# A change to a kernel

A Trainium2 kernel in raw Bass. Each change is traced through the code before it is run; then its result is given, and at the end why.

## The inputs

From the reference program:

~~~python
kernel_name = 'mk_recurrent_d1_jaxref_r4_5720d6'
~~~

The reference program's inputs, by name, type and shape:

~~~text
L0_attn_x: float32 [2, 2048, 256]
L0_attn_Ws: float32 [16, 256]
L0_attn_bs: float32 [16]
L0_attn_Wi: float32 [16, 256]
L0_attn_bi: float32 [16]
L0_attn_Wo: float32 [256, 16]
L0_attn_bo: float32 [256]
L0_attn_Wg: float32 [256, 256]
L0_attn_bg: float32 [256]
L0_attn_ln_w: float32 [256]
L0_attn_ln_b: float32 [256]
L0_attn_A: float32 [16, 16]
L0_ffn_input_ids: int32 [2, 128]
L0_ffn_gate_w: float32 [16, 256]
L0_ffn_gate_b: float32 [16]
L0_ffn_w13: float32 [16, 256, 256]
L0_ffn_w2: float32 [16, 256, 128]
L0_ffn_w13_s: float32 [256, 256]
L0_ffn_w2_s: float32 [256, 128]
~~~

## The kernel

This version passes the check below. Parts that the changes do not touch are left out, as marked.

~~~python
import concourse.bass as bass
from concourse import mybir
from contextlib import ExitStack
import numpy as np
PHASE_TILES = (12, 8, 12)
GROUP_TILES = (4, 4, 4, 8, 4, 4, 4)
# ... lines 7 to 15 stand in the diff
                        h_states):
    f32, f16, bf16, i32, u32 = (mybir.dt.float32, mybir.dt.float16, mybir.dt.bfloat16, mybir.dt.int32,
                                mybir.dt.uint32)
    ALU, ACT, AX = mybir.AluOpType, mybir.ActivationFunctionType, mybir.AxisListType
    P = 128
    T, D = x.shape
    KD = D // P
    NT = T // P
    E = router_wt.shape[2]
    N = rec_at.shape[0]
    F = w2t.shape[0]
    TOPK = 4
    ROUTE_SCALE = 2.5
    EPS = 1e-5
    BT = 4
    NB = NT // BT
    BW = BT * P
    G = P // N
    L = 16
    C = BW // L
    SEQS = 2
    XS, WS = 16.0, 64.0
    DESCALE = 1.0 / (XS * WS)
    GT = 2 * BT
    NG = NT // GT
# ... lines 41 to 52 stand in the diff
    GRP_STEPS = [sum(5 + 2 * n for n in GROUP_TILES[:g]) for g in range(NGRP)]
    FIRST_GROUPS = [g for g in range(NGRP) if GRP0[g] < TILE0[1]]
# ... lines 55 to 66 stand in the diff
    STAGES = 4
    SPLIT3 = ((0, 0), (0, 1), (1, 0))
    SLOTS = 3
    ORDER_E = (E, *range(E))
    RS = 2 * E
    NHALF = NT // 2
    HK = 3 * N + 3
    PASSES = T // SEQS // L - 1
    WARM = 10
    STEPS = (WARM, L)
    VL = 8
    ROOT_GUESS, ROOT_STEPS = float(0x5F3759DF), 3
    SCALE_STEPS = 6 + 3 * ROOT_STEPS
    X_RING, XN_RING = 4, 6
    XB_RING, YS_RING, AHEAD = 6, 5, 5
    XB_SHIFT = 2
    FT = 2
    NU = NT // FT
    FIN_RING = 3
    XF_RING = 2
    XM_RING = 2
    NORM_AT = {0: 4, 1: 5, 2: 6, 4: 7}
    LOW_AT = {0: 3, 1: 4, 2: 5, 3: 6, 5: 7}
# ... lines 90 to 96 stand in the diff
    ctx = ExitStack()
    with ctx:
        def sb(name, shape, dt=f32):
            return ctx.enter_context(nc.sbuf_tensor(name, shape, dt))
        def sem(name):
            return ctx.enter_context(nc.semaphore(name))
        w_all = sb("w_all", [P, E, WE], f16)
        w_shared = sb("w_shared", [P, WE], f16)
        mix_sb = sb("mix_sb", [P, NT, D])
        sh_hT = sb("sh_hT", [P, 2, T], f16)
        xn_parts = sb("xn_parts", [P, XN_RING, BT, 2, D], f16)
        fin_flat = xn_parts[:, :, :, :, :].rearrange("p r b i d -> p (r b i d)").bitcast(f32)
        fin_y = fin_flat[:, 0:FIN_RING * FT * TOPK * D].rearrange("p (r n k d) -> p r n k d", r=FIN_RING, n=FT, k=TOPK)
        fin_sum = fin_y[:, :, :, 0, :]
        x_ring = sb("x_ring", [P, X_RING, BT, D])
        x_flat = x_ring[:, :, :, :].rearrange("p r b d -> p (r b d)")
        H_rows = x_flat[:, 0:T // 2].bitcast(f16)
        r_at = G * D
        u_sb = x_flat[:, r_at:r_at + BW].rearrange("p (c j) -> p c j", j=L)
        H = [x_flat[:, r_at + (1 + i) * BW:r_at + (2 + i) * BW].rearrange("p (c j) -> p c j", j=L) for i in range(2)]
        H_p = x_flat[:, r_at + 3 * BW:r_at + 4 * BW].bitcast(f16).rearrange("p (i c j) -> p i c j", i=2, j=L)
        u_tok = x_flat[:, r_at + BW:r_at + 2 * BW].rearrange("p (i g n) -> p i g n", i=BT, g=G)
        x_m = x_flat[:, r_at:r_at + XM_RING * FT * D].rearrange("p (r n d) -> p r n d", r=XM_RING, n=FT)
        f_at = r_at + XM_RING * FT * D
        x_fin = x_flat[:, f_at:f_at + XF_RING * FT * D].rearrange("p (r n d) -> p r n d", r=XF_RING, n=FT)
        PW = 2 * 2 * D
        xn_f = sb("xn_f", [P, 2, BT, D])
        xn_flat = xn_f[:, :, :, :].rearrange("p r b d -> p (r b d)")
        xg_T = xn_flat[:, 0:PW].bitcast(f16).rearrange("p (s w) -> p s w", s=2)
        silu_sb = xn_flat[:, PW:PW + 4 * F].rearrange("p (s b f) -> p s b f", s=2, b=2)
        h_sb = xn_flat[:, PW + 4 * F:PW + 8 * F].rearrange("p (s b f) -> p s b f", s=2, b=2)
        y_ring = sb("y_ring", [P, YS_RING, 2, D])
        xT_at = [mix_sb[:, (b + 1) * BT:(b + 2) * BT, :].rearrange("p n d -> p (n d)") for b in range(NB - 1)]
        xT_at.append(y_ring[:, :, :, :].rearrange("p r b d -> p (r b d)")[:, 0:BT * D])
        xT = [v.bitcast(f16).rearrange("p (i k t) -> p i k t", i=2, k=KD) for v in xT_at]
        w_stage = sb("w_stage", [P, STAGES, WH])
        st_flat = w_stage[:, :, :].rearrange("p s w -> p (s w)")
        x_blk = st_flat[:, 0:XB_RING * PW // 2].bitcast(f16).rearrange("p (r b w) -> p r b w", r=XB_RING, b=2)
        sh_silu = sb("sh_silu", [P, BW])
        sh_h = sb("sh_h", [P, BW])
        h_parts = sh_h[:, :].bitcast(f16).rearrange("p (s b i f) -> p s b i f", s=2, b=2, i=2)
        hT_sb = sh_silu[:, :].bitcast(f16).rearrange("p (s b i f) -> p s b i f", s=2, b=2, i=2)
        scratch, at = mix_sb[:, NT - 6:NT, :].rearrange("p n d -> p (n d)"), [0]
# ... lines 140 to 150 left out
        lnb_rep = scratch_of(KD * P, "p (k m) -> p k m", k=KD)
        gate_b = scratch_of(D)
        stats = sb("stats", [P, NT, 6])
        mean_var = sb("mean_var", [P, NT, 2])
        var2 = sb("var2", [P, 2, NT])
        rstd2 = sb("rstd2", [P, 2, NT])
        newton = sb("newton", [P, 2, NT])
        xs_scale, xs_bias = sb("xs_scale", [P, NT]), sb("xs_bias", [P, NT])
        q_bias, z_ratio = sb("q_bias", [P, NT]), sb("z_ratio", [P, NT])
        ident_f, ident_h = sb("ident_f", [P, P]), sb("ident_h", [P, P], f16)
        shift_f = sb("shift_f", [P, P])
        before_h, ones_h = sb("before_h", [P, P], f16), sb("ones_h", [P, P], f16)
        ones_col = sb("ones_col", [P, 1])
        zero_h = sb("zero_h", [P, 2 * D], f16)
        zero_e = sb("zero_e", [P, E])
        lnw_sb, lnb_sb = sb("lnw_sb", [P, KD]), sb("lnb_sb", [P, KD])
        router_f, rs_p = sb("router_f", [P, KD, E]), sb("rs_p", [P, 2, KD, RS], f16)
        router_bias = sb("router_bias", [P, E])
        gate_p = sb("gate_p", [P, 2, KD, D], f16)
        gate_bias = sb("gate_bias", [P, D])
        sbias, state_bias = sb("sbias", [P, 2]), sb("state_bias", [P, 1])
        rec_bd = sb("rec_bd", [P, P])
        bias_in, bias_f = sb("bias_in", [1, D]), sb("bias_f", [1, D])
        bias_part = sb("bias_part", [1, 3, D], f16)
        outw_f, outw_c, outw_rows = sb("outw_f", [P, D]), sb("outw_c", [P, D], f16), sb("outw_rows", [P, D], f16)
        silu_first = sb("silu_first", [P, 1])
        start = [sb(f"start{i}", [P, C]) for i in range(2)]
        scan_pre = sb("scan_pre", [P, 2, C])
        differ, differ_max, flag = sb("differ", [P, C]), sb("differ_max", [P, 1]), sb("flag", [1, 1], i32)
        scores = sb("scores", [P, NT, E])
        biased = sb("biased", [P, GT, E])
        top8, idx8 = sb("top8", [P, GT, 8]), sb("idx8", [P, GT, 8], u32)
        idx_h = sb("idx_h", [P, GT, TOPK], f16)
        iota_e, open_row = sb("iota_e", [P, E], f16), sb("open_row", [P, E])
        place = sb("place", [P, 2])
        chosen = sb("chosen", [P, NT, TOPK, E], f16)
        chosen_2 = sb("chosen_2", [P, GT, 2, E], f16)
        chosen_any = sb("chosen_any", [P, NT, E], f16)
        NREG = 3 + len(LAST_GROUPS)
        count_i, pages_i = sb("count_i", [P, 2, E], i32), sb("pages_i", [P, 2, E], i32)
        page_end = sb("page_end", [P, NREG, E])
        new_pages = [sb(f"new_pages{i}", [P, 2, E]) for i in range(2 + len(LAST_GROUPS))]
# ... lines 193 to 199 stand in the diff
        passed, passed_n = sb("passed", [P, NREG, E]), sb("passed_n", [P, 1])
        passed_h = sb("passed_h", [P, 1], f16)
        experts_i = sb("experts_i", [1, P], i32)
        slot_e, slot_jump = sb("slot_e", [P, GT, E]), sb("slot_jump", [P, 2, GT, E])
# ... lines 204 to 210 stand in the diff
        GATES = [GATE, bank[3]]
        RANK_BANK = [bank[3], bank[1], bank[7]]
        RANK_SETS = 3
        AT_COUNT, AT_EXPERTS = 192, 256
        EXPERT_BANK = [bank[3], bank[7], bank[7]]
        GU, HT, YP, SP = [bank[2], bank[3]], bank[4], bank[5], [bank[6], bank[7]]
        x_view = x.rearrange("(n p) d -> p n d", p=P)
        o_view = out.rearrange("(n p) d -> p n d", p=P)
        xs_view = x_slots.rearrange("(b p) w -> p b w", p=P)
        ys_view = y_slots.rearrange("(b p) d -> p b d", p=P)
        def routed(n, part, tiles=1):
            at_ = n % NHALF * RS
            v = ROUTE[n // NHALF][:, at_:at_ + tiles * RS].rearrange("p (n e) -> p n e", e=RS)
            return v[:, :, part * E:(part + 1) * E]
        SCAN = bank[6]
        def scan_cols(j):
            return SCAN[:, j * C:(j + 1) * C]
        def scan_count(p, i):
            return p * WARM + i + p
        def scan_at(p, i):
            return i + (L - WARM) * (1 - p)
        def rank_cols(g):
            first = 0 if g == SECOND_GROUP else (g - (SECOND_GROUP + 1) * (g > SECOND_GROUP)) * BT * E
            return RANK_BANK[phase_of_group[g]][:, first:first + GROUP_TILES[g] * E]
        def count_cols(i):
            first = AT_COUNT + max(i - 2, 0) * E
            return RANK_BANK[min(i, 2)][:, first:first + E]
        def expert_cols(t):
            first = KNOWN[t - 1] if t else 0
            return EXPERT_BANK[t][0:1, AT_EXPERTS:AT_EXPERTS + KNOWN[t] - first]
        x_in = [sem(f"x_in{i}") for i in range(X_RING)]
        router_in, rb_in, lnw_in, lnb_in = sem("router_in"), sem("rb_in"), sem("lnw_in"), sem("lnb_in")
        sb_in, ib_in, rec_in = sem("sb_in"), sem("ib_in"), sem("rec_in")
        gate_in, state_in, input_in = sem("gate_in"), sem("state_in"), sem("input_in")
        gb_in, ob_in, br_in = sem("gb_in"), sem("ob_in"), sem("bias_rows_in")
        outw_in, h_stored, h_placed = sem("outw_in"), sem("h_stored"), sem("h_placed")
        w_in = [sem(f"w_in{i}") for i in range(STAGES)]
        filled = [sem(f"filled{s}") for s in range(NPHASE)]
        x_slotted = [sem(f"x_slotted{b}") for b in range(NB)]
        xb_in = [sem(f"x_block_in{i}") for i in range(XB_RING)]
        y_out = [sem(f"y_out{i}") for i in range(YS_RING)]
        y_in = [[sem(f"y_in{i}_{k}") for k in range(TOPK)] for i in range(FIN_RING)]
# ... lines 253 to 256 left out
        zeroed, diagonal, shifted = sem("zeroed"), sem("diagonal"), sem("shifted")
        ones_set, before_set, iota_set = sem("ones_set"), sem("before_set"), sem("iota_set")
        h_ones = sem("h_ones")
        router_split, bn_done, bn_agg, scale_step, ratio_step = (sem("router_split"), sem("bn_done"), sem("bn_agg"),
                                                                 sem("scale_step"), sem("ratio_step"))
        x_lo, xT_lo, choose_step, any_done, page_step, slot_step = (
            sem("x_lo"), sem("xT_lo"), sem("choose_step"), sem("any_done"), sem("page_step"), sem("slot_step"))
        slots_made, passed_step, passed_int, experts_step = (sem("slots_made"), sem("passed_step"), sem("passed_int"),
                                                             sem("experts_step"))
        w_lo, sh_hidden, sh_lo, gate_pre = sem("w_lo"), sem("sh_hidden"), sem("sh_lo"), sem("gate_pre")
        gate_w_step, gate_b_step, state_step, state_b_step = (sem("gate_w_step"), sem("gate_b_step"), sem("state_step"),
                                                              sem("state_b_step"))
        out_b_step, outw_step, weights_step = sem("out_b_step"), sem("outw_step"), sem("weights_step")
        scan_added = sem("scan_added")
        u_scaled, scan_carry, flag_step, h_lo_state = (sem("u_scaled"), sem("scan_carry"), sem("flag_step"),
                                                       sem("h_lo_state"))
        q_low_done = sem("q_low_done")
        pair_hidden, pair_lo, pair_hT = sem("pair_hidden"), sem("pair_lo"), sem("pair_hT")
        mix_gated, mix_done, combined, product, summed = (sem("mix_gated"), sem("mix_done"), sem("combined"),
                                                          sem("product"), sem("summed"))
        x_normed, x_hi, xT_hi, scored = sem("x_normed"), sem("x_hi"), sem("xT_hi"), sem("scored")
        w_hi, sh_silu_done, sh_hi, gate_done = sem("w_hi"), sem("sh_silu_done"), sem("sh_hi"), sem("gate_done")
        u_made, tanh_done, h_hi_state = sem("u_made"), sem("tanh_done"), sem("h_hi_state")
        pair_xT, pair_silu, pair_hi, pair_y = sem("pair_xT"), sem("pair_silu"), sem("pair_hi"), sem("pair_y")
        q_done, silu_done = sem("q_done"), sem("silu_done")
        x_t, logits, ranked, counted, experts_mm = (sem("x_t"), sem("logits"), sem("ranked"), sem("counted"),
                                                    sem("experts_mm"))
        sh_up_g, sh_up_u, gate_mm, u_t = sem("sh_up_g"), sem("sh_up_u"), sem("gate_mm"), sem("u_t")
        state_b_mm, gate_b_mm = sem("state_b_mm"), sem("gate_b_mm")
        scan_mm, flag_mm, mix_mm, sh_down = sem("scan_mm"), sem("flag_mm"), sem("mix_mm"), sem("sh_down")
        pair_t, pair_gu, pair_ht, pair_down = sem("pair_t"), sem("pair_gu"), sem("pair_ht"), sem("pair_down")
        fb_sum, fb_state, fb_next, fb_copied, fb_end_act, fb_end_dve = (
            sem(f"fb_{k}") for k in ("sum", "state", "next", "copied", "end_act", "end_dve"))
        def take(eng, s):
            eng.wait_ge(s, 1)
            eng.sem_inc(s, -1)
        def differs(eng):
            eng.wait_ge(flag_step, 3)
            return eng.value_load(flag[0:1, 0:1], min_val=0, max_val=P * C)
        U_SLOT = 4
        SILU, PRODUCT, ADD, STORE = 6, 7, 8, 11
        SCAN0 = [6, 24]
# ... lines 299 to 313 stand in the diff
            for p in range(2):
                at_ = slot - SCAN0[p]
                if 0 <= at_ < STEPS[p] // 2 * 3 and at_ % 3 < 2:
                    return p, at_ // 3 * 2 + at_ % 3
            return None
        def unit_place(slot, offset):
            return UNIT_SLOT.get(slot - offset)
        def in_tail(c, offset):
            return c >= len(UNIT_PAIR) or SLOTS * UNIT_PAIR[c] + offset >= SLOTS * (NPAIR + 2)
        def tile_order(c):
            if c < NU - 1:
                return [(k, j) for k in range(TOPK) for j in range(FT)]
            return [(k, j) for j in range(FT) for k in range(TOPK)]
        def xb_at(n):
            return (n + XB_SHIFT) % XB_RING
        def under(n):
            first, width = xb_at(n) * PW // 2, PW // 2
            stages = range(first // WH, (first + width - 1) // WH + 1)
            return [max(w for w in range(E + 1) if w % STAGES == i) for i in stages]
        def y_landed(n):
            return 16 * (n // YS_RING + 1)
        block = ctx.enter_context(nc.Block())
        @block.sync
        def _(eng):
            def load_x(b):
                if b >= X_RING:
                    eng.wait_ge(x_normed, b - X_RING + 1)
                eng.dma_start(x_ring[:, b % X_RING, :, :], x_view[:, b * BT:(b + 1) * BT, :]).then_inc(x_in[b % X_RING], 16)
            def load_weights(n):
                e_idx, i = ORDER_E[n], n % STAGES
                if n >= STAGES:
                    eng.wait_ge(w_lo, n - STAGES + 1)
                eng.dma_start(w_stage[:, i, 0:WG], w13t[:, e_idx, :]).then_inc(w_in[i], 16)
                eng.dma_start(w_stage[:, i, WG:WH], w2t[:, e_idx, :]).then_inc(w_in[i], 16)
            def fill(s, first, end):
                rows = x_slots[first * P:end * P, :].rearrange("(p b) w -> p b w", p=P)
                eng.dma_start(rows, zero_h[:, None, :].to_broadcast([P, end - first, 2 * D])).then_inc(filled[s], 16)
            EARLY = (2, 5)
            def fill_piece(i):
                fill(1 if i < FILLED_AHEAD[1] else 2, *FILL_PIECES[i])
            for b in range(X_RING):
                load_x(b)
            load_weights(0)
            eng.wait_ge(zeroed, 1)
            fill(0, 0, E)
            eng.wait_ge(zeroed, 5)
            for g in range(G):
                eng.dma_start(rec_bd[g * N:(g + 1) * N, g * N:(g + 1) * N], rec_at).then_inc(rec_in, 16)
            for n in range(1, STAGES):
                load_weights(n)
            for b in range(X_RING, NB):
                load_x(b)
                if b == X_RING + 1:
                    for i in range(EARLY[0]):
                        fill_piece(i)
            for i in range(EARLY[0], EARLY[1]):
                fill_piece(i)
            for n in range(STAGES, E + 1):
                load_weights(n)
                if STAGES < n <= STAGES + len(FILL_PIECES) - EARLY[1]:
                    fill_piece(EARLY[1] + n - STAGES - 1)
            def load_blocks(n):
                b = PAIRS[n]
                if n < XB_RING:
                    eng.wait_ge(w_lo, max(under(n)) + 1)
                if n >= XB_RING:
                    eng.wait_ge(pair_t, n - XB_RING + 1)
# ... lines 381 to 389 stand in the diff
            def store_y(n):
                b = PAIRS[n]
                eng.wait_ge(pair_y, n + 1)
                eng.dma_start(ys_view[:, b:b + 2, :], y_ring[:, n % YS_RING, :, :]).then_inc(y_out[n % YS_RING], 16)
            def load_x_again(c):
                r = c % XF_RING
                if c >= XF_RING:
                    eng.wait_ge(summed, c - XF_RING + 1)
                eng.dma_start(x_fin[:, r, :, :], x_view[:, c * FT:(c + 1) * FT, :]).then_inc(xf_in[r], 16)
            def load_x_quiet(c):
                r = c % XM_RING
                if c == 0:
                    eng.wait_ge(h_lo_state, 1)
                if c >= XM_RING:
                    eng.wait_ge(mix_done, c - XM_RING + 1)
                eng.dma_start(x_m[:, r, :, :], x_view[:, c * FT:(c + 1) * FT, :]).then_inc(xm_in[r], 16)
            def store_states():
                eng.wait_ge(h_hi_state, 1)
                eng.wait_ge(h_lo_state, 1)
                eng.dma_start(h_states, H_p[:, :, :, :].rearrange("p i c j -> p (i c j)")).then_inc(h_stored, 16)
            def place_states():
                eng.wait_ge(h_stored, 16)
                eng.wait_ge(h_ones, 1)
                for row, i in enumerate((0, 1, 0)):
                    eng.dma_start(H_rows[row * N:(row + 1) * N, :].rearrange("n (g c) -> n g c", g=G),
                                  h_states.rearrange("(g n) (i c) -> i n g c", g=G, i=2)[i]).then_inc(h_placed, 16)
            def store_out(c):
                eng.wait_ge(summed, c + 1)
                eng.dma_start(o_view[:, c * FT:(c + 1) * FT, :], mix_sb[:, c * FT:(c + 1) * FT, :]).then_inc(stored, 16)
            def beside(slot):
                if slot == PARTS + 1:
                    store_states()
                if slot == STATES_SLOT:
                    place_states()
                if (c := mix_place(slot, -8)) is not None:
                    load_x_quiet(c)
                if (c := unit_place(slot, -6)) is not None:
                    load_x_again(c)
                if (c := unit_place(slot, STORE)) is not None:
                    store_out(c)
            for n in range(AHEAD):
                load_blocks(n)
# ... lines 432 to 440 left out
            for c in range(len(UNIT_PAIR), NU):
# ... lines 442 to 444 left out
            for j in range(FT):
                n = (NU - 1) * FT + j
                eng.wait_ge(summed, NU + j)
                eng.dma_start(o_view[:, n, :], mix_sb[:, n, :]).then_inc(stored, 16)
            eng.wait_ge(stored, 16 * (NU - 1 + FT))
        @block.gpsimd
        def _(eng):
# ... lines 452 to 459 left out
            eng.iota(place[:, :], pattern=[[KNOWN[1], 2]], base=E, channel_multiplier=1,
# ... lines 461 to 492 left out
            def beside_scatter(i):
                if HEAD_FREE <= i < HEAD_SCATTERS:
                    head_step(int((i - HEAD_FREE) / PER_HEAD_STEP))
                elif i >= HEAD_SCATTERS:
                    half_pair(SCATTER_HALF + int((i - HEAD_SCATTERS) / PER_HALF_SCATTER))
            def beside_gather(i):
                h = GATHER_HALF + int(i / PER_HALF_GATHER)
                if h <= 2 * NPAIR:
                    half_pair(h)
            def slot_x(s):
                for n in range(TILE0[s], TILE0[s] + PHASE_TILES[s]):
                    if n in GRP0:
                        eng.wait_ge(slots_made, GRP0.index(n) + 1)
                    if n == TILE0[s]:
                        eng.wait_ge(filled[s], 16 * max(1, FILLED_AHEAD[s] - FILLED_AHEAD[max(s - 1, 0)]))
                    b = n // BT
                    for k in range(TOPK):
                        beside_scatter(n * TOPK + k)
                        eng.indirect_dma_start(
                            out=x_slots,
                            out_offset=bass.IndirectOffsetOnAxis(ap=slot_u[:, n * TOPK + k:n * TOPK + k + 1], axis=0),
                            in_=xn_parts[:, b % XN_RING, n % BT, :, :].rearrange("p i d -> p (i d)"),
                            in_offset=None).then_inc(x_slotted[b], 16)
            def gather_y(c):
                r = c % FIN_RING
                if c == 0 or READY_PAIR[c] > READY_PAIR[c - 1]:
                    for n in range(READY_PAIR[c] - YS_RING, READY_PAIR[c]):
                        eng.wait_ge(y_out[n % YS_RING], y_landed(n))
                if c == 0:
                    for b in range(NB):
                        eng.wait_ge(x_slotted[b], 16 * TOPK * BT)
                if c >= FIN_RING:
                    eng.wait_ge(product, c - FIN_RING + 1)
                for i, (k, j) in enumerate(tile_order(c)):
                    n = c * FT + j
                    beside_gather(c * FT * TOPK + i)
                    eng.indirect_dma_start(
                        out=fin_y[:, r, j, k, :], out_offset=None, in_=y_slots[0:2 * READY_PAIR[c] * P, :],
                        in_offset=bass.IndirectOffsetOnAxis(ap=slot_u[:, n * TOPK + k:n * TOPK + k + 1], axis=0))\
                        .then_inc(y_last if c == NU - 1 and j == 0 else y_in[r][k], 16)
# ... lines 533 to 537 left out
            for c in range(NU):
                gather_y(c)
        @block.tensor
        def _(eng):
# ... lines 542 to 546 left out
            def x_transpose_part(b, part):
                s, made, taken = b % XN_RING, (x_hi, x_lo)[part], (xT_hi, xT_lo)[part]
                eng.wait_ge(made, b + 1)
                if b == NB - 1 and part == 1:
                    eng.wait_ge(slots_made, SECOND_GROUP + 1)
                    eng.wait_ge(page_step, PAGE0[SECOND_GROUP] + 17)
                if b:
                    eng.wait_ge(taken, b)
                transposed(part, lambda j: xn_parts[:, s, j % BT, part, (j // BT) * P:(j // BT + 1) * P], 2 * BT, x_t)
# ... lines 556 to 558 left out
            def route_batch(b):
# ... lines 560 to 564 left out
                for i in range(BT):
                    n = b * BT + i
# ... lines 567 to 571 left out
            def rank(g):
# ... lines 573 to 575 left out
                if g == SECOND_GROUP:
                    eng.wait_ge(xT_lo, NB - 1)
                if g == LAST_GROUPS[0]:
                    eng.wait_ge(u_made, 1)
                elif g in LAST_GROUPS:
                    eng.wait_ge(slots_made, g)
                    eng.wait_ge(page_step, PAGE0[g])
# ... lines 583 to 585 left out
                for n in range(t0) if g < SECOND_GROUP else ():
# ... lines 587 to 593 left out
            def count(i):
                first, last = ((0, TILE0[1] - 1) if i == 0 else
                               (GRP0[SECOND_GROUP + i - 1], GRP0[SECOND_GROUP + i - 1] + GROUP_TILES[SECOND_GROUP + i - 1] - 1))
                for n in range(first, last + 1):
                    mm = eng.matmul(count_cols(i), ones_h[:, :], chosen_any[:, n, :], start=n == first, stop=n == last)
                mm.then_inc(counted, 1)
            def experts(t):
                first = KNOWN[t - 1] if t else 0
                at_ = first if t < 2 else 0
                eng.wait_ge(passed_step, 3 * t + 3)
                if t == 1:
                    eng.wait_ge(slots_made, LAST_GROUPS[0] + 1)
                    eng.wait_ge(page_step, PAGE0[LAST_GROUPS[1]])
                if t == 2:
                    eng.wait_ge(slots_made, NGRP)
                eng.matmul(expert_cols(t), passed_h[:, :], ident_h[:, at_:at_ + KNOWN[t] - first], start=True,
# ... lines 610 to 668 left out
            for b in range(NB):
# ... lines 670 to 672 left out
                if b == SECOND_AT:
                    rank(SECOND_GROUP)
# ... lines 675 to 683 left out
            def load_experts(b0):
                t = min(t for t in range(NPHASE) if b0 < E + KNOWN[t])
                eng.wait_ge(experts_step, t + 1)
                at_ = b0 - E
                values = nc.values_load_multi_w_load_instructions(
                    expert_of[0:1, at_:at_ + VL], engines=[eng.engine], min_val=0, max_val=E - 1,
# ... lines 690 to 692 left out
            def weights_of(b, first, end):
                if b < E:
                    return w_all[:, b, first:end]
                return w_all[:, bass.ds(expert_value[b], 1), first:end]
# ... lines 697 to 743 left out
            def u_transpose():
# ... lines 745 to 747 left out
                for i in range(BT):
# ... lines 749 to 795 left out
            def shared_down(c):
                if c == 0:
                    eng.wait_ge(slots_made, NGRP)
                    eng.wait_ge(page_step, PAGE0[LAST_GROUPS[-1]] + 8)
# ... lines 800 to 810 left out
            def beside(slot):
                if slot == 1:
                    u_transpose()
                if slot in RANK_SLOT:
                    rank(RANK_SLOT[slot])
                    count(RANK_SLOT[slot] - SECOND_GROUP + 1)
# ... lines 817 to 848 left out
            for c in range(len(UNIT_PAIR), NU):
                shared_down(c)
        @block.vector
        def _(eng):
            def norm_stats(b):
                eng.wait_ge(x_in[b % X_RING], 16 * (b // X_RING + 1))
                for n in range(b * BT, (b + 1) * BT):
                    eng.bn_stats(stats[:, n, :], x_ring[:, b % X_RING, n % BT, :]).then_inc(bn_done, 1)
                for n in range(b * BT, (b + 1) * BT):
                    eng.wait_ge(bn_done, n + 1)
                    eng.bn_aggr(mean_var[:, n, :], stats[:, n, :]).then_inc(bn_agg, 1)
            def norm_scale(g):
# ... lines 861 to 866 left out
                eng.tensor_scalar(t.bitcast(i32), var2[:, :, r].bitcast(i32), 1, None,
                                  ALU.arith_shift_right).then_inc(scale_step, 1)
                eng.wait_ge(scale_step, base + 3)
                eng.tensor_scalar(y.bitcast(i32), t.bitcast(i32), -1.0, ROOT_GUESS, ALU.mult, ALU.add).then_inc(scale_step, 1)
# ... lines 871 to 899 left out
            def choose_scores(g):
                nt, at_ = GROUP_TILES[g], GRP_STEPS[g]
                r = slice(GRP0[g], GRP0[g] + nt)
                eng.wait_ge(scored, (GRP0[g] + nt - 1) // BT + 1)
# ... lines 904 to 941 left out
            def pages_first():
# ... lines 943 to 951 left out
                eng.tensor_tensor_scan(end, f, zero_e[:, :], float(E), ALU.add, ALU.add).then_inc(page_step, 1)
                eng.tensor_scalar(full_rows[:, :], f, float(P), None, ALU.mult).then_inc(page_step, 1)
                eng.wait_ge(page_step, 5)
                eng.scalar_tensor_tensor(out=jump_0[:, :], in0=end, scalar=-float(P), in1=open_row[:, :], op0=ALU.mult,
                                         op1=ALU.add).then_inc(page_step, 1)
                eng.scalar_tensor_tensor(out=first_row[:, :], in0=end, scalar=float(P), in1=full_rows[:, :], op0=ALU.mult,
                                         op1=ALU.subtract).then_inc(page_step, 1)
            def room_first():
                eng.wait_ge(page_step, 7)
                eng.scalar_tensor_tensor(out=room[0][:, :], in0=full_rows[:, :], scalar=float(P), in1=count_cols(0),
                                         op0=ALU.add, op1=ALU.subtract).then_inc(page_step, 1)
                eng.wait_ge(page_step, 8)
                eng.scalar_tensor_tensor(out=row_at[0][:, :], in0=open_row[:, :], scalar=float(P), in1=room[0][:, :],
                                         op0=ALU.add, op1=ALU.subtract).then_inc(page_step, 1)
            def pages_second():
                base, both = PAGE0[SECOND_GROUP], new_pages[1]
                full, touched = both[:, 0, :], both[:, 1, :]
                end_full, end_part = page_end[:, 1, :], page_end[:, 2, :]
                eng.wait_ge(counted, 2)
                eng.wait_ge(page_step, base)
                eng.tensor_tensor(over[:, :], count_cols(1), room[0][:, :], ALU.subtract).then_inc(page_step, 1)
                eng.wait_ge(page_step, base + 1)
                eng.tensor_scalar(count_i[:, 0, :], over[:, :], 0.0, 0.0, ALU.add, ALU.max).then_inc(page_step, 1)
                eng.tensor_scalar(count_i[:, 1, :], over[:, :], float(P - 1), 0.0, ALU.add, ALU.max).then_inc(page_step, 1)
                eng.wait_ge(page_step, base + 3)
                eng.tensor_scalar(pages_i[:, :, :], count_i[:, :, :], 7, None, ALU.arith_shift_right).then_inc(page_step, 1)
                eng.wait_ge(page_step, base + 4)
                eng.tensor_copy(both[:, :, :], pages_i[:, :, :]).then_inc(page_step, 1)
                eng.wait_ge(page_step, base + 5)
                eng.tensor_tensor(part[:, :], touched, full, ALU.subtract).then_inc(page_step, 1)
                eng.tensor_tensor_scan(end_full, full, zero_e[:, :], page_end[:, 0, E - 1:E], ALU.add, ALU.add)\
                    .then_inc(page_step, 1)
                eng.scalar_tensor_tensor(out=room_2[:, :], in0=full, scalar=float(P), in1=room[0][:, :], op0=ALU.mult,
                                         op1=ALU.add).then_inc(page_step, 1)
                eng.wait_ge(page_step, base + 8)
                eng.tensor_tensor_scan(end_part, part[:, :], zero_e[:, :], page_end[:, 1, E - 1:E], ALU.add, ALU.add)\
                    .then_inc(page_step, 1)
                eng.tensor_tensor(start_1[:, :], end_full, full, ALU.subtract).then_inc(page_step, 1)
                eng.wait_ge(page_step, base + 10)
                eng.scalar_tensor_tensor(out=jump_1[:, :], in0=start_1[:, :], scalar=float(P), in1=room[0][:, :],
                                         op0=ALU.mult, op1=ALU.subtract).then_inc(page_step, 1)
                eng.tensor_tensor(jump_2[:, :], end_part, part[:, :], ALU.subtract).then_inc(page_step, 1)
                eng.wait_ge(page_step, base + 12)
                eng.tensor_tensor(jump_1[:, :], jump_1[:, :], row_at[0][:, :], ALU.subtract).then_inc(page_step, 1)
# ... lines 996 to 1014 stand in the diff
                eng.wait_ge(counted, i + 2)
                eng.wait_ge(page_step, base)
                eng.tensor_tensor(over[:, :], count_cols(i + 1), room[i][:, :], ALU.subtract).then_inc(page_step, 1)
                eng.wait_ge(page_step, base + 1)
                eng.tensor_scalar(count_i[:, 0, :], over[:, :], float(P - 1), 0.0, ALU.add, ALU.max).then_inc(page_step, 1)
                eng.wait_ge(page_step, base + 2)
                eng.tensor_scalar(pages_i[:, 0, :], count_i[:, 0, :], 7, None, ALU.arith_shift_right).then_inc(page_step, 1)
                eng.wait_ge(page_step, base + 3)
                eng.tensor_copy(new_pages[i + 1][:, 0, :], pages_i[:, 0, :]).then_inc(page_step, 1)
            def pages_placed(g):
                i, base = g - SECOND_GROUP, PAGE0[g]
                new, end = new_pages[i + 1][:, 0, :], page_end[:, i + 2, :]
                eng.wait_ge(page_step, base + 4)
                eng.tensor_tensor_scan(end, new, zero_e[:, :], page_end[:, i + 1, E - 1:E], ALU.add, ALU.add)\
                    .then_inc(page_step, 1)
                eng.wait_ge(page_step, base + 5)
                eng.tensor_tensor(start_1[:, :], end, new, ALU.subtract).then_inc(page_step, 1)
                eng.wait_ge(page_step, base + 6)
                eng.scalar_tensor_tensor(out=jump_1[:, :], in0=start_1[:, :], scalar=float(P), in1=room[i][:, :],
                                         op0=ALU.mult, op1=ALU.subtract).then_inc(page_step, 1)
                eng.wait_ge(page_step, base + 7)
                eng.tensor_tensor(jump_1[:, :], jump_1[:, :], row_at[i][:, :], ALU.subtract).then_inc(page_step, 1)
            def room_left(g):
                i, base = g - SECOND_GROUP, PAGE0[g]
                new = new_pages[i + 1][:, 0, :]
                eng.wait_ge(page_step, base + 8)
                eng.tensor_tensor(left[:, :], row_at[i][:, :], count_cols(i + 1), ALU.add).then_inc(page_step, 1)
                eng.scalar_tensor_tensor(out=room[i + 1][:, :], in0=new, scalar=float(P), in1=over[:, :], op0=ALU.mult,
                                         op1=ALU.subtract).then_inc(page_step, 1)
                eng.scalar_tensor_tensor(out=moved[:, :], in0=new, scalar=0.0, in1=jump_1[:, :], op0=ALU.is_gt,
                                         op1=ALU.mult).then_inc(page_step, 1)
                eng.wait_ge(page_step, base + 11)
                eng.tensor_tensor(row_at[i + 1][:, :], left[:, :], moved[:, :], ALU.add).then_inc(page_step, 1)
            def route_slots(g):
                nt, base = GROUP_TILES[g], SLOT0[g]
                phase = phase_of_group[g]
                start_, limit, jump = ((first_row, full_rows, jump_0) if phase == 0 else
                                       (row_at[g - SECOND_GROUP], room[g - SECOND_GROUP], jump_1))
                def on_tiles(v):
                    return v[:, None, :].to_broadcast([P, nt, E])
                ranks = rank_cols(g).rearrange("p (n e) -> p n e", e=E)
                past, past_2, at_ = slot_jump[:, 0, 0:nt, :], slot_jump[:, 1, 0:nt, :], slot_e[:, 0:nt, :]
                eng.wait_ge(page_step, 7 if phase == 0 else PAGE0[g] + (15 if phase == 1 else 8))
# ... lines 1058 to 1073 left out
            def route_rows(g):
# ... lines 1075 to 1082 left out
                eng.tensor_copy(slot_u[:, t0 * TOPK:(t0 + nt) * TOPK].bitcast(i32), slot_f[:, 0:nt * TOPK])\
                    .then_inc(slots_made, 1)
            def pages_passed(t):
                n_reg = (1, 2, NREG)[t]
                at_ = place[:, t // 2:t // 2 + 1]
                eng.wait_ge(page_step, (4, PAGE0[SECOND_GROUP] + 7, PAGE0[LAST_GROUPS[-1]] + 5)[t])
# ... lines 1089 to 1095 left out
            def page_experts(t):
                first, end = (KNOWN[t - 1] if t else 0), KNOWN[t]
                ints = experts_i[:, 0:end - first]
# ... lines 1099 to 1101 left out
                eng.tensor_scalar(expert_of[:, first:end], ints, E - 1, None, ALU.bitwise_and).then_inc(experts_step, 1)
# ... lines 1103 to 1177 left out
            def gates(b, half):
# ... lines 1179 to 1183 left out
                for i2 in range(2):
                    n = b * BT + half * 2 + i2
                    last = eng.scalar_tensor_tensor(out=mix_sb[:, n, :], in0=GATES[half][:, i2 * D:(i2 + 1) * D],
# ... lines 1187 to 1189 left out
            def u_ratio(h):
# ... lines 1191 to 1194 left out
                eng.tensor_tensor(u_tok[:, :, g0:g1, :].rearrange("p i g n -> p g i n"),
                                  routed(h * NHALF, 1, NHALF).rearrange("p (g i) n -> p g i n", i=BT),
                                  z_ratio[:, h * NHALF:(h + 1) * NHALF].rearrange("p (g i) -> p g i", i=BT)[:, :, :, None]
                                  .to_broadcast([P, G // 2, BT, N]), ALU.mult).then_inc(u_scaled, 1)
# ... lines 1199 to 1233 left out
            for b in range(NB):
# ... lines 1235 to 1249 left out
                if b == SECOND_AT:
                    pages_second()
                    route_slots(SECOND_GROUP)
                    route_rows(SECOND_GROUP)
# ... lines 1254 to 1282 left out
            def route_weights():
# ... lines 1284 to 1288 left out
                eng.tensor_tensor(topk_w[:, :, :], topk_w[:, :, :], norm[:, :, None].to_broadcast([P, NT, TOPK]),
# ... lines 1290 to 1376 left out
            LAST = NU - 1
# ... lines 1378 to 1389 left out
            def multiply_last(j):
                tile = mix_sb[:, LAST * FT + j, :]
                eng.wait_ge(silu_done, LAST + 1 + j)
                eng.wait_ge(mix_done, NU)
# ... lines 1394 to 1409 left out
            def beside(slot):
# ... lines 1411 to 1414 left out
                for g, first in CHOOSE_SLOT.items():
                    if slot == first:
                        choose_scores(g)
                    if slot == first + 2:
                        choose_largest(g)
                    if slot == first + 4:
                        choose_index(g)
                    if slot == first + 6:
                        choose_marks(g)
                for g, first in PAGE_SLOT.items():
                    if slot == first:
                        pages_over(g)
                    if slot == first + 1:
                        pages_placed(g)
                    if slot == first + 2:
                        route_slots(g)
                    if slot == first + 3:
                        route_rows(g)
                    if slot == first + 4 and g < NGRP - 1:
                        room_left(g)
                for t, first in PASSED_SLOT.items():
                    if slot == first:
                        pages_passed(t)
                    if slot == first + 4:
# ... lines 1439 to 1479 left out
            for c in range(len(UNIT_PAIR) - 1, NU - 1):
# ... lines 1481 to 1501 left out
        def _(eng):
# ... lines 1503 to 1516 left out
            def x_norm_values(b):
# ... lines 1518 to 1520 left out
                for i in range(BT):
                    n = b * BT + i
# ... lines 1523 to 1525 left out
            def x_high(b):
                eng.wait_ge(x_normed, b + 1)
                if b >= XN_RING:
                    eng.wait_ge(x_slotted[b - XN_RING], 16 * TOPK * BT)
# ... lines 1530 to 1546 left out
            def route_batch(b):
                eng.wait_ge(logits, b + 1)
                eng.activation(scores[:, b * BT:(b + 1) * BT, :], routed(b * BT, 0, BT), ACT.Tanh,
# ... lines 1550 to 1563 left out
            def gates(b, half):
                n = b * BT + half * 2
# ... lines 1566 to 1691 left out
            for c in range(len(UNIT_PAIR) - 1, NU - 1):
                if in_tail(c, SILU):
                    silu(c)
            for j in range(FT):
                s = fin_sum[:, (NU - 1) % FIN_RING, j, :]
                eng.wait_ge(combined, TOPK * (FT * (NU - 1) + j + 1))
                eng.activation(s, s, ACT.Silu, scale=1.0 / WS).then_inc(silu_done, 1)
def kernel(**inputs):
# ... lines 1700 to 1702 left out
    P = 128
# ... lines 1704 to 1732 left out
    x_slots = nc.dram_tensor("x_slots", (PAGES * P, 2 * D), mybir.dt.float16, kind="Internal").ap()
    y_slots = nc.dram_tensor("y_slots", (PAGES * P, D), mybir.dt.float32, kind="Internal").ap()
# ... lines 1735 to 1738 left out
~~~

## The check

Each version is built for the chip and then run in the instruction-level simulator with its race detector on. The run must end, and the outputs must be finite and agree with the reference within bounds. A version can fail by a data race, a semaphore race, a deadlock, NaN or inf, wrong values, a read of memory that it has not written, or a refusal by the build. The simulator fills memory that was never written with NaN and refuses most reads of bytes that still belong to an earlier tile.

## Change 1, to the kernel above

~~~diff
--- before.py
+++ after.py
@@ -7,9 +7,7 @@
 EXPERTS, CHOICES, TILES = 16, 4, 32
 FULL_FIRST = PHASE_TILES[0] * CHOICES - EXPERTS + 1
 FULL_SECOND = (PHASE_TILES[0] + PHASE_TILES[1]) * CHOICES - 2 * EXPERTS + 1
-CLOSED = EXPERTS - CHOICES
-MAIN_PAGES = TILES * CHOICES + CLOSED
-EXPERT_TABLE = 144
+MAIN_PAGES = TILES * CHOICES
 PAGES = MAIN_PAGES + EXPERTS
 def recurrent_gated_moe(nc: bass.Bass, x, w13t, w2t, router_wt, router_b, gate_wt, gate_b_row, state_wt, input_wt,
                         state_b, input_b, rec_at, out_wt, out_b_row, ln_w, ln_b, out, x_slots, y_slots,
@@ -41,12 +39,12 @@
     NPHASE = len(PHASE_TILES)
     TILE0 = [sum(PHASE_TILES[:s]) for s in range(NPHASE)]
     PHASE_BATCHES = [range(TILE0[s] // BT, (TILE0[s] + PHASE_TILES[s]) // BT) for s in range(NPHASE)]
-    KNOWN = [FULL_FIRST // 8 * 8, FULL_SECOND // 8 * 8, EXPERT_TABLE]
-    OPEN_AT = KNOWN[0]
+    KNOWN = [FULL_FIRST // 8 * 8, FULL_SECOND // 8 * 8, MAIN_PAGES]
+    OPEN_AT = KNOWN[1]
     PAIRS = [*range(E, E + OPEN_AT, 2), *range(0, E, 2), *range(E + OPEN_AT, PAGES, 2)]
     NPAIR = len(PAIRS)
-    PHASE_PAIR = [0, KNOWN[0] // 2, (KNOWN[1] + E) // 2]
-    FILL_PIECES = [(first, min(first + 8, PAGES)) for first in range(E + KNOWN[1], PAGES, 8)]
+    PHASE_PAIR = [0, KNOWN[0] // 2, KNOWN[1] // 2]
+    FILL_PIECES = [(first, first + 8) for first in range(E + KNOWN[1], PAGES, 8)]
     FILLED_AHEAD = (0, 4, len(FILL_PIECES))
     NGRP = len(GROUP_TILES)
     GRP0 = [sum(GROUP_TILES[:g]) for g in range(NGRP)]
@@ -55,12 +53,11 @@
     SECOND_GROUP = len(FIRST_GROUPS)
     LAST_GROUPS = list(range(SECOND_GROUP + 1, NGRP))
     phase_of_group = {g: 0 if g < SECOND_GROUP else 1 if g == SECOND_GROUP else 2 for g in range(NGRP)}
-    PAGE0 = {g: 9 if g == SECOND_GROUP else 31 + 12 * (g - SECOND_GROUP - 1) for g in (SECOND_GROUP, *LAST_GROUPS)}
+    PAGE0 = {g: 9 if g == SECOND_GROUP else 30 + 12 * (g - SECOND_GROUP - 1) for g in (SECOND_GROUP, *LAST_GROUPS)}
     SLOT_STEPS = [9 if g == SECOND_GROUP else 6 for g in range(NGRP)]
     SLOT0 = [sum(SLOT_STEPS[:g]) for g in range(NGRP)]
-    READY_PAIR = [PHASE_PAIR[2] if (c + 1) * 2 <= TILE0[1] else
-                  (EXPERTS + CHOICES * TILE0[2]) // 2 if (c + 1) * 2 <= TILE0[2] else
-                  (EXPERTS + CLOSED + CHOICES * BT * -(-(c + 1) * 2 // BT)) // 2 for c in range(NT // 2)]
+    READY_PAIR = [PHASE_PAIR[2] + EXPERTS // 2 if (c + 1) * 2 <= TILE0[1] else
+                  EXPERTS // 2 + CHOICES * max(TILE0[2], BT * -(-(c + 1) * 2 // BT)) // 2 for c in range(NT // 2)]
     WG, W2 = KD * 2 * F, D
     WH = WG + W2
     WE = 2 * WH
@@ -90,7 +87,7 @@
     TURN_AT = {1: 3, 2: 4, 3: 5, 4: 6, 6: 7}
     SECOND_AT = 4
     HEAD_FIRST = [sum(6 if a in TURN_AT else 4 for a in range(b)) for b in range(NB + 1)]
-    PER_HEAD_STEP, PER_HALF_SCATTER, PER_HALF_GATHER = 1.4, 1.4, 1.3
+    PER_HEAD_STEP, PER_HALF_SCATTER, PER_HALF_GATHER = 1.4, 1.65, 1.3
     HEAD_FREE = 3
     HEAD_SCATTERS = HEAD_FREE + int(HEAD_FIRST[NB] * PER_HEAD_STEP)
     SCATTER_HALF, GATHER_HALF = 5, 74
@@ -193,7 +190,7 @@
         room = [sb(f"room{i}", [P, E]) for i in range(2 + len(LAST_GROUPS))]
         row_at = [sb(f"row_at{i}", [P, E]) for i in range(2 + len(LAST_GROUPS))]
         full_rows, first_row, jump_0 = sb("full_rows", [P, E]), sb("first_row", [P, E]), sb("jump_0", [P, E])
-        over, left, past_room = sb("over", [P, E]), sb("left", [P, E]), sb("past_room", [P, E])
+        over, left = sb("over", [P, E]), sb("left", [P, E])
         part, room_2 = sb("part", [P, E]), sb("room_2", [P, E])
         start_1, jump_1, jump_2 = sb("start_1", [P, E]), sb("jump_1", [P, E]), sb("jump_2", [P, E])
         moved, moved_2 = sb("moved", [P, E]), sb("moved_2", [P, E])
@@ -204,7 +201,7 @@
         picked = sb("picked", [P, GT, TOPK, E])
         slot_f = sb("slot_f", [P, GT * TOPK])
         slot_u = sb("slot_u", [P, NT * TOPK], u32)
-        expert_of = sb("expert_of", [1, EXPERT_TABLE], i32)
+        expert_of = sb("expert_of", [1, MAIN_PAGES], i32)
         topk_w, norm = sb("topk_w", [P, NT, TOPK]), sb("norm", [P, NT])
         bank = [ctx.enter_context(nc.psum_tensor(f"bank{i}", [P, 512], f32)) for i in range(8)]
         TP, ROUTE, SG, SU, GATE = [bank[0], bank[1]], [bank[2], bank[6]], bank[4], bank[5], bank[7]
@@ -299,15 +296,15 @@
         SHIFT = {21: 0, 48: 1}
         OUT_SLOT = 43
         CHECK, FALLBACK, PARTS = 50, 54, 55
-        UNIT_PAIR = tuple(40 + 10 * c // 3 for c in range(12))
-        STATES_SLOT = 92
+        UNIT_PAIR = tuple(40 + 10 * c // 3 for c in range(10))
+        STATES_SLOT = 86
         RANK_SLOT = {6: 4, 21: 5, 36: 6}
         EXPERT_SLOT = {17: 1, 46: 2}
         CHOOSE_SLOT = {5: 13, 6: 28}
         PAGE_SLOT = {4: 8, 5: 23, 6: 38}
         PASSED_SLOT = {1: 15, 2: 44}
         UNIT_SLOT = {SLOTS * p: c for c, p in enumerate(UNIT_PAIR)}
-        MIX_SLOT = {99 + 6 * c: c for c in range(NU)}
+        MIX_SLOT = {93 + 6 * c: c for c in range(NU)}
         def mix_place(slot, offset):
             return MIX_SLOT.get(slot - offset)
         def scan_place(slot):
@@ -381,9 +378,8 @@
                 if n in PHASE_PAIR:
                     for batch in PHASE_BATCHES[PHASE_PAIR.index(n)]:
                         eng.wait_ge(x_slotted[batch], 16 * TOPK * BT)
-                if n == PHASE_PAIR[1]:
+                if n == PHASE_PAIR[2]:
                     eng.wait_ge(filled[0], 16)
-                if n == PHASE_PAIR[2]:
                     eng.wait_ge(filled[1], 16 * FILLED_AHEAD[1])
                     eng.wait_ge(filled[2], 16 * (FILLED_AHEAD[2] - FILLED_AHEAD[1]))
                 eng.dma_start(x_blk[:, xb_at(n), :, :], xs_view[:, b:b + 2, :]).then_inc(xb_in[n % XB_RING], 16)
@@ -996,19 +992,18 @@
                 eng.tensor_tensor(jump_2[:, :], jump_2[:, :], end_full, ALU.subtract).then_inc(page_step, 1)
                 eng.wait_ge(page_step, base + 14)
                 eng.tensor_scalar(jump_2[:, :], jump_2[:, :], float(P), None, ALU.mult).then_inc(page_step, 1)
-                eng.tensor_scalar(past_room[:, :], over[:, :], 0.0, None, ALU.max).then_inc(page_step, 1)
             def room_second():
                 base, touched = PAGE0[SECOND_GROUP], new_pages[1][:, 1, :]
-                eng.wait_ge(page_step, base + 16)
+                eng.wait_ge(page_step, base + 15)
                 eng.tensor_tensor(left[:, :], row_at[0][:, :], count_cols(1), ALU.add).then_inc(page_step, 1)
-                eng.scalar_tensor_tensor(out=room[1][:, :], in0=touched, scalar=float(P), in1=past_room[:, :], op0=ALU.mult,
+                eng.scalar_tensor_tensor(out=room[1][:, :], in0=touched, scalar=float(P), in1=over[:, :], op0=ALU.mult,
                                          op1=ALU.subtract).then_inc(page_step, 1)
                 eng.scalar_tensor_tensor(out=moved[:, :], in0=touched, scalar=0.0, in1=jump_1[:, :], op0=ALU.is_gt,
                                          op1=ALU.mult).then_inc(page_step, 1)
                 eng.tensor_tensor(moved_2[:, :], part[:, :], jump_2[:, :], ALU.mult).then_inc(page_step, 1)
+                eng.wait_ge(page_step, base + 19)
+                eng.tensor_tensor(left[:, :], left[:, :], moved[:, :], ALU.add).then_inc(page_step, 1)
                 eng.wait_ge(page_step, base + 20)
-                eng.tensor_tensor(left[:, :], left[:, :], moved[:, :], ALU.add).then_inc(page_step, 1)
-                eng.wait_ge(page_step, base + 21)
                 eng.tensor_tensor(row_at[1][:, :], left[:, :], moved_2[:, :], ALU.add).then_inc(page_step, 1)
             def pages_over(g):
                 i, base = g - SECOND_GROUP, PAGE0[g]
~~~

### Trace

1. The hunks in order.
- Constants: MAIN_PAGES 140 to 128, so PAGES 156 to 144; CLOSED and EXPERT_TABLE go.
- KNOWN becomes [32, 48, 128], OPEN_AT 32 to 48, PHASE_PAIR [0,16,32] to [0,16,24], and FILL_PIECES loses its `min`.
- PAGE0 of the last groups 31+12k to 30+12k; READY_PAIR rewritten.
- PER_HALF_SCATTER 1.4 to 1.65 (GpSimd pacing).
- `past_room` is removed; `expert_of` becomes [1,128].
- UNIT_PAIR 12 to 10 entries, STATES_SLOT 92 to 86, MIX_SLOT base 99 to 93.
- load_blocks: the fill waits all move to PHASE_PAIR[2].
- pages_second loses its last op; room_second reads `over`, with waits lowered by one.

2. Meaning of the room change. `over` is count minus room[0]. If over > 0, touched is ceil(over/128), and touched*128 - over equals the old value. If over <= 0, touched is (over+127 clipped at 0)>>7 = 0, so room[1] = -over, the rows still free in the page, where the old value was 0. Then row_at[1] = row_at[0] + count + 0 + part*jump_2, with part = 0: the next free row of the same page. The open page now stays open for phase 2, so every reader of pages 0..15 must wait for phase 2.

3. Are those readers late enough? PAIRS is now pages 16..63 (n = 0..23), pages 0..15 (n = 24..31), then 64..143 (n = 32..71); NPAIR is 72. At n = 24, `if n in PHASE_PAIR` gives index 2, batches 5, 6 and 7, each at 16*TOPK*BT. The same n waits filled[0], filled[1] at 64 and filled[2] at 96. At n = 16 batches 3 and 4 are waited. Open pages are therefore read after every scatter.

4. Are pages 16..47 full after phase 0, and 48..63 after phase 1? Phase 0 holds 48*128 = 6144 rows, with at most 127 of each expert outside full pages: 4112 rows, at least 33 full pages. After phase 1, 10240 rows less at most 16*255 leaves 6160, at least 49. Scans number full pages first (`end_full` precedes `end_part`), so 32 and 48 hold. Pages 16..63 need no zero fill, which is why n = 16 can drop filled[0].

5. Does 128 main pages suffice? For one expert the main pages are max(f0, ceil(c/128)-1), because the open page takes 128 rows before anything new is opened. Both terms are at most c/128, so the sum is at most 4 pages per tile, 128 in total. The old surplus of 12 paid only for closed pages.

6. Fill. FILL_PIECES runs 64..143 in eights, ten whole pieces, so dropping `min` overruns nothing. Pieces 0-1 and 2-4 go early; the weight loop gives n = 5..9, pieces 5..9. Pieces 0..3 post to filled[1] (64) and the other six to filled[2] (96); `slot_x` waits 16*4 and 16*6. Phase 1 scatters below page 16+80 = 96, which pieces 0..3 cover to 95. Counts agree.

7. page_step counts. In pages_second: over 1, count_i 3, pages_i 4, copy 5, part 6, end_full 7, room_2 8, end_part 9, start_1 10, jump_1 and jump_2 12, jump_1 13, jump_2 14, multiply 15. room_second waits +15; left 16, room[1] 17, moved 18, moved_2 19; waits +19; left 20; waits +20; row_at[1] 21. Thus 9+21 = 30, the new PAGE0. Groups 4 and 5 add 12 each: 30, 42, 54. Every read-after-write on VectorE here has a semaphore wait, which the Trainium skill requires because the drain alone gives no visibility.

8. One wait with a literal was not edited: `eng.wait_ge(page_step, PAGE0[SECOND_GROUP] + 17)` on TensorE before the last low transposes. It guards bank[1], where count_cols(1) sits (RANK_BANK[1]) and TP also writes. The last reader is `left`, once step 17, now step 16. The Trainium skill states VectorE's queue is strict FIFO, so step 17 follows 16; the wait is later than needed. It is still reached, since room[1] follows with no foreign wait. `route_slots` waits +15, the final jump_2: exact.

9. Is `over` still intact when room[1] reads it? Its next writer is pages_over(4), which waits page_step 30, meaning row_at[1] is done. The operands are both SBUF and start at partition 0, so the instruction is legal. No printed line uses `past_room` any more.

10. Expert table. expert_cols widths are 32, 16 and 80; bank columns reach 336, the identity slice 0..80 and experts_i 80 of 128. load_experts reads 8 at b0-16; the last is 120..127, inside [1,128]. `place` column 1 starts at 16+48 = 64, matching t = 2. Pages 48..63 are now used from n = 16, about slot 48, while their experts come at slots 15 to 19.

11. Gather limits. READY_PAIR is 32 for c = 0..5: pages 0..63, which cover phase 0's at most 48 main pages. c = 6..9 gives 8+40 = 48, pages below 96. c = 10 gives 56, page 112 = 16+96. c = 15 gives 72 = NPAIR. In each case the first READY pairs are exactly pages 0..2*READY-1, so no row of y_slots is unwritten.

12. Can GpSimd deadlock, as scatters interleave with half pairs? HEAD_FIRST[8] is 42, so HEAD_SCATTERS is 61. At i = 127, h = 5 + int(66/1.65) = 45, about pair 22. Pairs from 24 need all scatters done; the old 1.4 would give 52, pair 26, which would cycle. The new value stays below 48. At i = 80, 96 and 112 the earlier calls reached h = 16, 25 and 35, pairs 8, 12 and 17, ahead of the slots 11, 26 and 41 where route_rows runs for groups 4 to 6. h = 32 comes at i = 106, after phase 1 ended at 79.

13. Is the margin of two pairs enough while SyncE blocks on load_blocks(24)? Pairs to 23 are loaded; with AHEAD = 5 the block falls near pair 19, and five y slots allow pair 20 or 21 to be written. Pair 22's hidden value then needs a transpose of at most 23 if the pipeline looks one pair ahead. The body of half_pair and the pair loops are left out, so this is the thin spot.

14. On the gather side h <= 144 is met at i = 91. Before gather c = 10 h reached 134, pair 67, over READY 56; before c = 12 all halves are issued. The product wait of c = 11 is unit 8, slot 205, about pair 68; h = 140 covers it.

15. Slots. The last unit is pair 70: 210+11 = 221, inside 222. The last mix is 93+90 = 183. load_x_quiet(0) at 85 waits h_lo_state, place_states at 86 waits h_stored, and x_fin loads start at 114 on the same queue, after those waits.

16. Weighing: numbering, capacity, fill and step counts all close. The riskiest new access is the read of open pages that phase 2 still scatters into, closed by `if n in PHASE_PAIR` at n = 24. The remaining doubt is a deadlock around pair 22 to 24. A pass is forecast.

Verdict before the run: it passes the check (chance of passing: 85 in 100).

### Result

The version passed the check. It also gave the right result on a Trainium2 chip.

## Why change 1 passed

A near version deadlocked:

~~~text
DeadlockException: Deadlock detected!
simulate(): machine quiescent with 5 timeline(s) still parked — deadlock:
  Core 0: PE waits for SP, SP waits for PL, PL waits for PE.
  The program has branches, so an instruction said to be still to come may never run.
  Core 0: PE is stuck at I-5176 (EventSemaphore, just before kernel.py:541): x_block_in0 (Sem135) is 64 and must be >= 80. SP I-229 (DMACopy, kernel.py:385) would add 16, but comes 2 instructions after I-227, where SP is stuck; 7 more instructions would add to it.
[cut]
~~~

From that version to this one:

~~~diff
--- before.py
+++ after.py
@@ -88,5 +88,5 @@
     SECOND_AT = 4
     HEAD_FIRST = [sum(6 if a in TURN_AT else 4 for a in range(b)) for b in range(NB + 1)]
-    PER_HEAD_STEP, PER_HALF_SCATTER, PER_HALF_GATHER = 1.4, 1.4, 1.3
+    PER_HEAD_STEP, PER_HALF_SCATTER, PER_HALF_GATHER = 1.4, 1.65, 1.3
     HEAD_FREE = 3
     HEAD_SCATTERS = HEAD_FREE + int(HEAD_FIRST[NB] * PER_HEAD_STEP)
~~~

The easiest break is a ring of waits at pair 24. The change moves the third entry of `PHASE_PAIR` from 32 to 24, because open pages now keep taking rows. At n = 24 `if n in PHASE_PAIR` makes SyncE wait `x_slotted` of batches 5 to 7 for every scatter. GpSimd issues those scatters in order, with pair halves between them, so no half that needs block 24 may come before scatter 127.

`PER_HALF_SCATTER` at 1.65 keeps that: `HEAD_SCATTERS` is 61, and at i = 127 the half is 5 + int(66/1.65) = 45. At 1.4 it is 52, and 50 comes already at i = 124.

The near version differs only in that number. Its message has PE short of 80 on `x_block_in0`. With `XB_RING` 6, 80 on semaphore 0 means block 24. SP I-229, the load that would add 16, stands behind I-227, where SP is stuck, and SP waits for PL, which waits for PE. I-227 is likely one of the `x_slotted` waits; the message does not name its semaphore.

The rest closes in the code: the `page_step` counts up to `room_second` end at 30, the ten fill pieces give 64 and 96, and 128 main pages suffice. The order of waits comes from the code, the ring from the message.

The trace in hindsight. The forecast was right. Step 12 decided it and predicted that the old 1.4 "would cycle"; the near run confirms this. One count in it is false: "At i = 80, 96 and 112 the earlier calls reached h = 16, 25 and 35, pairs 8, 12 and 17". Before the wait at i = 80 the last call is i = 79, which gives 5 + int(18/1.65) = 15, pair 7. The conclusion stands, since slot 11 lies near pair 3.

Step 13 guessed at left-out bodies of `half_pair` and the pair loops; the pass settles its doubt that two pairs of margin might be too few, though not its guess of pair 20 or 21. Steps 8 and 14 also lean on left-out call sites. Step 1 overstates one hunk with "the fill waits all move to PHASE_PAIR[2]": only the `filled[0]` wait moves there, since the other two already stood under `if n == PHASE_PAIR[2]:`.

To carry over. When a change moves the wait for all scatters to an earlier pair, recount at the last scatter how many pair halves GpSimd has already issued between scatters. That count must stay below the first half that needs the waited block.
